# A change to a kernel

A Trainium2 kernel in raw Bass. Each change is traced through the code before it is run; then its result is given, and at the end why.

## The inputs

From the reference program:

~~~python
kernel_name = 'mk_adj_resnorm_d2_adj_r2_2d63a9'
~~~

The reference program's inputs, by name, type and shape:

~~~text
x: float32 [3327, 128]
adj: float32 [3327, 3327]
L0_gnn_W1: float32 [64, 128]
L0_gnn_W2: float32 [64, 64]
L0_gnn_W3: float32 [64, 128]
L0_gnn_U1: float32 [2, 128, 128]
L0_gnn_U2: float32 [2, 128, 128]
L0_gnn_ln_g: float32 [128]
L0_gnn_ln_b: float32 [128]
L1_gnn_gat_W: float32 [3, 128, 128]
L1_gnn_gat_a: float32 [3, 256, 1]
L1_gnn_edge_Wih: float32 [384, 128]
L1_gnn_edge_Whh: float32 [384, 128]
L1_gnn_edge_bih: float32 [384]
L1_gnn_edge_bhh: float32 [384]
L1_gnn_node_Wih: float32 [384, 128]
L1_gnn_node_Whh: float32 [384, 128]
L1_gnn_node_bih: float32 [384]
L1_gnn_node_bhh: float32 [384]
~~~

## The kernel

This version passes the check below. Parts that the changes do not touch are left out, as marked.

~~~python
from contextlib import ExitStack
import concourse.bass as bass
from concourse import mybir
F32 = mybir.dt.float32
I32 = mybir.dt.int32
BF16 = mybir.dt.bfloat16
ALU = mybir.AluOpType
ACT = mybir.ActivationFunctionType
AX = mybir.AxisListType
P = 128
NEG = -9.0e15
EPS = 1e-5
# ... lines 13 to 19 left out
SEG = (256, 64)
FINE_SEG = 16
ROUND_SEG = 128
SORTED = 48
# ... lines 24 to 27 left out
    def sb(name, shape, dt=F32):
        return ctx.enter_context(nc.sbuf_tensor(name, shape, dt))
    def ps(name, shape, dt=F32):
        return ctx.enter_context(nc.psum_tensor(name, shape, dt))
    def sem(name):
        return ctx.enter_context(nc.semaphore(name))
# ... lines 34 to 45 left out
def load_flag(eng, w, flag, regs):
    for q in range(4):
        eng.reg_load(regs[q], w["flag_int"][32 * q:32 * q + 1, 0:1])
# ... lines 49 to 56 stand in the diff
    while side ** 3 < times:
        side += 1
    with eng.If(eng.snap(flag) > least):
        with eng.Fori(0, side):
# ... lines 61 to 73 left out
        self.width = width
        self.scalars = sb("scalars", [P, len(self.NAMES), 2])
        n_fine = -(-width // FINE_SEG)
        self.fine = sb("cand", [P, n_fine, 8])
        self.cand = [self.fine[:, k * (n_fine // 2):(k + 1) * (n_fine // 2), :] for k in range(2)]
# ... lines 79 to 93 left out
        self.work = sb("work", [P, width + 8])
# ... lines 95 to 114 left out
        def tops(k):
            return self.cand[k][:, 0:n_seg, :].rearrange("p a b -> p (a b)")
# ... lines 117 to 127 left out
    def begin(self, eng, tiles=2):
# ... lines 129 to 132 left out
        both, one = self.both, self.one
        last, tau = self.sorted[:, :, SORTED - 1], self.sorted[:, :, SORTED]
        tops = [self.sorted[:, k, 0:SORTED] for k in range(2)]
# ... lines 136 to 165 left out
        width = cand[0].shape[1]
# ... lines 167 to 175 left out
        step = FIRST_STEP
# ... lines 177 to 229 left out
    def end(self, eng, both_ways, tiles=2, spills=False):
# ... lines 231 to 286 left out
        cand = self.round_cand[:, :, :].rearrange("p a b -> p (a b)")
        work, spare = self.work[:, 0:self.width], self.work[:, 0:n_seg * 8]
# ... lines 289 to 305 left out
        step = FIRST_STEP
# ... lines 307 to 382 left out
        eng.match_replace(out=self.work[:, :], in_to_replace=self.hits[:, k, 8 * n:8 * n + 8], in_values=src,
                          imm_value=BIG_E)
    def drop_ties(self, eng, k):
        eng.match_replace(out=self.work[:, ::-1], in_to_replace=self.drops[:, k, :], in_values=self.work[:, ::-1],
                          imm_value=-1.0)
# ... lines 388 to 391 left out
    def select(self, eng, k, e_pad, kind, flag, regs, both_ways, found=False):
# ... lines 393 to 450 left out
def layer0(nc, d, dims, H, ident):
    N, NP, T = dims
    PAIRS = T // 2
    CH = 512
    SEGS = [-(-NP // g) for g in SEG]
# ... lines 456 to 469 stand in the diff
        adj = [sb(f"adj{i}", [P, NP]) for i in range(2)]
# ... lines 471 to 483 stand in the diff
        inv_sums = sb("inv_sums", [P, T])
# ... lines 485 to 491 stand in the diff
        accR, taken, accA = rows_bank[:, 0:P + 1], taken_bank[:, 0:P + 1], small_bank[:, 3 * P:4 * P]
        xz = ps("xz", [P, 4, P])
        xt, zp = xz[:, 0:2, :], xz[:, 2:4, :]
        flagT = small_bank[0:1, 0:2 * P].rearrange("p (k n) -> p k n", k=2)
        slots = small_bank[:, 2 * P:2 * P + 4]
        place_banks = lg + tr
# ... lines 498 to 507 stand in the diff
        qs_ready, qs_free = sem("l0_qs_ready"), sem("l0_qs_free")
        lg_ready, lg_free = sem("l0_lg_ready"), sem("l0_lg_free")
# ... lines 510 to 518 left out
        zA_ready, zsA_ready = sem("l0_zA_ready"), sem("l0_zsA_ready")
        addedA = sem("l0_addedA")
# ... lines 521 to 525 left out
        taken_h1_ready, taken_q_made = sem("l0_taken_h1_ready"), sem("l0_taken_q_made")
        taken_q_ready = sem("l0_taken_q_ready")
# ... lines 528 to 531 left out
# ... lines 532 to 538 stand in the diff
            return (p + step * PAIRS) * 2 + slot
        def over_pairs(eng, pair, tail=1):
            with eng.Fori(0, (PAIRS - tail) // 2) as pp:
# ... lines 542 to 547 stand in the diff
        def units_of(p, hop):
            if at(p, TURN):
# ... lines 550 to 553 left out
# ... lines 554 to 581 stand in the diff
                            eng.wait_ge(adj_free, seq(hop, q, k) + 1)
                            eng.dma_start(adj[k][:, :], d["adjT"][bass.ds((q * 2 + k) * P, P), :]).then_inc(adj_loaded[k], 16)
                eng.wait_ge(addedA, 2 * PAIRS)
                eng.wait_ge(addedR, UNITS)
            @block.gpsimd
# ... lines 587 to 613 stand in the diff
                        eng.sem_inc(addedA, 1)
# ... lines 615 to 625 left out
                    def add_rows(u, hop):
                        q = u - hop * PAIRS
                        eng.wait_ge(zsR_ready, u + 1)
                        eng.tensor_tensor(H[:, bass.ds(q * 2, 2), :], H[:, bass.ds(q * 2, 2), :], zsR[:, :, :], ALU.add)
                        eng.drain()
                        eng.sem_inc(addedR, 1)
                    def pair(p, b, rest):
# ... lines 633 to 638 stand in the diff
                        eng.wait_ge(w_ready, seq(step, p, 0))
# ... lines 640 to 661 left out
                    def make_grid():
                        eng.memset(upto, 0.0)
# ... lines 664 to 669 stand in the diff
                        eng.affine_select(out=upto, in_=upto, compare_op=ALU.is_gt, fill=1.0, base=0,
# ... lines 671 to 681 stand in the diff
# ... lines 682 to 684 left out
            def _(eng):
# ... lines 686 to 714 stand in the diff
                    def rows(u, hop):
                        xf = XR[0] if hop == 0 else XR[2]
                        for k in range(2):
# ... lines 718 to 722 left out
                            for j in range(T):
                                mm = eng.matmul(accR[:, :], adj[k][:, j * P:(j + 1) * P], xf[:, j, :],
# ... lines 725 to 747 left out
                    def make_grid():
                        eng.wait_ge(grid_ready, 1)
                        eng.matmul(small_bank[:, 0:P], ones, upto, start=True, stop=True)
                        eng.matmul(small_bank[:, P:P + 1], upto, ones[:, 0:1], start=True, stop=True)\
                           .then_inc(grid_made, 1)
                        eng.wait_ge(grid_copied, 1)
                        eng.matmul(taken, hot[0], XR[0][:, 0, :], start=True, stop=False)
                    def take_rows(p):
                        eng.wait_ge(slots_ready, p + 1)
                        for k in range(2):
                            mm = eng.matmul(taken, hot[k],
# ... lines 759 to 761 left out
                    def project_taken():
                        eng.wait_ge(taken_copied, 1)
                        eng.wait_ge(zsA_ready, turn_of(step, PAIRS - 1) + 1)
                        eng.wait_ge(zsR_ready, LATE[0][0])
                        eng.transpose(xt[:, 0, :], taken_rows[:, 0:P], ident[:, :]).then_inc(taken_turned, 1)
# ... lines 767 to 773 stand in the diff
                        eng.wait_ge(xTA_ready, turn_of(step, PAIRS) + 1)
                        eng.matmul(zp[:, 0, :], xT[:, 0, :], UT[:, 1, step, :], start=True, stop=True).then_inc(zA_ready, 1)
                    def place_taken():
                        eng.wait_ge(home_ready, 1)
                        eng.wait_ge(lg_free, 2 + chunk(step, PAIRS, 0, NC - 1) + 1)
# ... lines 779 to 813 left out
                    def attend(p, b, k):
                        for c in range(NC + 1):
                            attend_part(p, b, k, c)
                    def turn_attended(p):
                        eng.wait_ge(rowA_ready, seq(step, p, 1) + 2)
                        eng.wait_ge(zsA_ready, turn_of(step, p) + 1)
                        for k in range(2):
                            mm = eng.transpose(xt[:, k, :], rowA[k][:, :], ident[:, :])
                        mm.then_inc(xtA_ready, 1)
                    def update(p):
# ... lines 824 to 854 stand in the diff
                            turn_rows(u, s)
                            update_rows(u, hop)
                    def pair_with_rows(p, b, rest, hop, next_hop):
# ... lines 858 to 880 left out
                    def late_rows():
                        rows(LATE[0][0], 1)
                        rows(LATE[1][0], 1)
                        eng.wait_ge(zsA_ready, turn_of(step, PAIRS - 1) + 2)
                        update_all_rows(LATE[0:1], 1)
# ... lines 886 to 908 stand in the diff
                        turn_flags(0)
# ... lines 910 to 916 stand in the diff
            def _(eng):
                eng.sem_inc(lg_free, 2)
                eng.sem_inc(rowA_ready, 1)
# ... lines 920 to 936 stand in the diff
                    def exps(p, b, k):
                        eng.wait_ge(negmax_ready, seq(step, p, k) + 1)
                        eng.activation(e[b][k][:, 0:N], e[b][k][:, 0:N], ACT.Exp, bias=negmax[k],
                                       accum_out=total[k])
                    def exp_tops(p):
                        eng.wait_ge(tops_ready, turn_of(step, p) + 1)
                        if at(p, PAIRS):
                            tops = find.fine[:, :, :].rearrange("p a b -> p (a b)")
                            eng.activation(tops, tops, ACT.Exp, bias=negmax[0])
                        for k in range(0 if at(p, PAIRS) else 2):
                            tops = (find.sorted[:, k, :] if step == 0 else
                                    find.cand[k][:, 0:SEGS[1], :].rearrange("p a b -> p (a b)"))
                            eng.activation(tops, tops, ACT.Exp, bias=negmax[k])
                        eng.drain()
                        eng.sem_inc(e_ready, 1)
# ... lines 952 to 986 left out
                    def copy_attended(p, b, k):
                        for c in range(NC):
                            copy_weights(p, k, c)
                        copy_row(p, b, k)
                    def copy_turned_attended(p):
                        eng.wait_ge(xtA_ready, turn_of(step, p) + 1)
                        eng.activation(xT[:, :, :], xt, ACT.Copy).then_inc(xTA_ready, 1)
                    def copy_update(p):
# ... lines 995 to 1002 stand in the diff
                            copy_weights(p, 0, c)
                        copy_row(p, b, 0)
                        for c in range(NC):
                            copy_weights(p, 1, c)
                            if rest and c == 2:
                                exps(p + 1, 1 - b, 1)
                            if rest and c == 3:
# ... lines 1010 to 1021 stand in the diff
                    def copy_taken():
                        eng.wait_ge(taken_ready, PAIRS)
                        eng.activation(taken_rows, taken, ACT.Copy).then_inc(taken_copied, 1)
                        eng.wait_ge(taken_turned, 1)
                        eng.activation(taken_T, xt[:, 0, :], ACT.Copy).then_inc(taken_T_ready, 1)
                        eng.wait_ge(taken_h1_made, 1)
# ... lines 1028 to 1034 stand in the diff
                            copy_update_rows(u)
                    def exps_of(p, b):
                        exps(p, b, 0)
                        exps(p, b, 1)
                        exp_tops(p)
# ... lines 1040 to 1051 stand in the diff
                            copy_logits(p + 2, b, 0)
                            copy_logits(p + 2, b, 1)
                        if rest:
# ... lines 1055 to 1071 left out
                    def copy_updated_taken():
                        eng.wait_ge(xtA_ready, turn_of(step, PAIRS) + 1)
# ... lines 1074 to 1119 stand in the diff
                        eng.tensor_scalar(negmax[k], rowmax[k], -1.0, None, ALU.mult).then_inc(negmax_ready, 1)
# ... lines 1121 to 1150 left out
                        eng.tensor_tensor(find.both("slot"), slots[:, 0:2], spilled, ALU.mult)
# ... lines 1152 to 1155 left out
                            eng.tensor_scalar(hot[k], slot_no, find.one("slot", k), None, ALU.is_equal)
# ... lines 1157 to 1164 left out
                    def select(p, b, k):
                        find.select(eng, k, e[b][k][:, :], kinds[k], flag, regs, step == 1,
                                    found=step == 1 and not at(p, PAIRS))
                        if step == 1:
                            eng.tensor_tensor(kept[k], kept[k], find.one("blank" if at(p, PAIRS) else "spilled", k),
                                              ALU.add)
                            eng.drain()
                        eng.reciprocal(inv_kept[b][k], kept[k]).then_inc(w_ready, 1)
# ... lines 1173 to 1177 left out
                    def pair(p, b, rest):
                        search(p)
                        read_flags(p)
                        select(p, b, 0)
                        if rest:
                            tops(p + 1, 1 - b, 0)
                        select(p, b, 1)
                        if rest:
                            tops(p + 1, 1 - b, 1)
                            give_tops()
# ... lines 1188 to 1219 left out
                        eng.sem_inc(home_ready, 1)
# ... lines 1221 to 1227 stand in the diff
                        eng.tensor_scalar(negmax[0], rowmax[0], -1.0, None, ALU.mult).then_inc(negmax_ready, 1)
# ... lines 1229 to 1240 left out
                        eng.wait_ge(flagT_ready, turn_of(step, PAIRS) + 1)
# ... lines 1242 to 1248 stand in the diff
                            eng.wait_ge(placed, c + 1)
# ... lines 1250 to 1257 stand in the diff
                    else:
                        number_rows()
                        over_pairs_with_rows(eng, pair_with_rows, ahead=0)
                        taken_batch()
def normalize_and_sum(nc, d, dims, H, ident, diag, epm, negs):
    N, NP, T = dims
# ... lines 1264 to 1266 left out
    NC = -(-T // 4)
    with ExitStack() as ctx:
        sb, ps, sem = scope(nc, ctx)
# ... lines 1270 to 1282 left out
        WT = sb("gat_WT_s", [P, HEADS, P])
# ... lines 1284 to 1299 left out
        loaded, stored = sem("g_loaded"), sem("g_stored")
# ... lines 1301 to 1371 left out
                def project():
                    eng.wait_ge(hT_ready, NC)
                    eng.wait_ge(v_ready, 1)
                    for j in range(T):
                        mm = eng.matmul(yp[:, j, :], hT[:, j * P:(j + 1) * P],
                                        V[:, :, :].rearrange("p a b -> p (a b)"), start=True, stop=True)
                    mm.then_inc(y_summed, 1)
# ... lines 1379 to 1514 left out
def attention(nc, d, dims, H, ident, epm, negs):
    N, NP, T = dims
    HEADS = 3
    PAIRS = T // 2
    NC = -(-NP // 512)
    PER_PAIR = 2 * HEADS * NC
    BANKS = 6
    RING = 6
    LEAD = BANKS - 1
    order = [(k, h) for k in range(2) for h in range(HEADS)]
    with ExitStack() as ctx:
        sb, ps, sem = scope(nc, ctx)
# ... lines 1527 to 1532 left out
        W = sb("gat_W_s", [P, HEADS, P])
# ... lines 1534 to 1548 left out
        loaded = sem("a_loaded")
# ... lines 1550 to 1571 left out
        def seq(p, n):
            return p * 2 * HEADS + n
        def chunk(p, g):
            return p * PER_PAIR + g
        def over_pairs(eng, pair):
            pair(0, True, False)
            with eng.Fori(1, PAIRS - 1) as p:
                pair(p, False, False)
            pair(PAIRS - 1, False, True)
# ... lines 1581 to 1654 left out
                def project(p, n):
                    k, h = order[n]
                    if h == HEADS - 1:
                        t = p * 2 + k
                        eng.wait_ge(rowsT_ready, seq(p, n) + 1)
                        eng.wait_ge(sup_copied, t)
                        for g in range(HEADS):
                            mm = eng.matmul(sup, W[:, g, :], rowsT[:, g, :],
                                            start=(g == 0), stop=(g == HEADS - 1))
                        mm.then_inc(sup_ready, 1)
# ... lines 1665 to 1720 left out
                def pair(p, first, last):
                    for n in range(len(order)):
                        before = None if first and n == 0 else (p, n - 1) if n else (p - 1, len(order) - 1)
                        if before is not None:
                            copy_rows(*before)
                        if n + 2 < len(order) or not last:
                            exp(p, n + 2)
                        if before is not None:
                            copy_turned(*before)
# ... lines 1730 to 1800 left out
                def pair(p, first, last):
                    for n in range(len(order)):
                        if n + 2 < len(order) or not last:
                            logits(p, n + 2, first and n == 0)
                        inverse(p, n)
                        weigh(p, n, first)
# ... lines 1807 to 1809 left out
def gates_and_output(nc, d, dims, H, ident, diag):
    N, NP, T = dims
    CH = 512
    NC = -(-NP // CH)
    UNITS = 2 * NC
    with ExitStack() as ctx:
        sb, ps, sem = scope(nc, ctx)
        hT = sb("o_hT", [P, NP])
        support = [sb(f"o_support{g}", [P, NP]) for g in range(2)]
        OT = sb("o_OT", [P, NP])
# ... lines 1820 to 1844 left out
        def cols(c):
            return slice(c * CH, c * CH + width(c))
# ... lines 1847 to 1990 left out
def program(nc, d, dims):
    N, NP, T = dims
    with ExitStack() as ctx:
        sb, ps, sem = scope(nc, ctx)
        H = sb("H", [P, T, P])
# ... lines 1996 to 2003 left out
def kernel(x, adj, L0_gnn_W1, L0_gnn_W2, L0_gnn_W3, L0_gnn_U1, L0_gnn_U2, L0_gnn_ln_g, L0_gnn_ln_b,
# ... lines 2005 to 2010 left out
    N, D = x.shape
    T = -(-N // P)
    T += T % 2
    NP = T * P
# ... lines 2015 to 2043 left out
~~~

## The check

Each version is built for the chip and then run in the instruction-level simulator with its race detector on. The run must end, and the outputs must be finite and agree with the reference within bounds. A version can fail by a data race, a semaphore race, a deadlock, NaN or inf, wrong values, a read of memory that it has not written, or a refusal by the build. The simulator fills memory that was never written with NaN and refuses most reads of bytes that still belong to an earlier tile.

## Change 1, to the kernel above

~~~diff
--- before.py
+++ after.py
@@ -49,8 +49,8 @@
     eng.reg_alu(flag, regs[0], regs[1], ALU.max)
     eng.reg_alu(flag, flag, regs[2], ALU.max)
     eng.reg_alu(flag, flag, regs[3], ALU.max)
-def segment_tops(eng, src, width, cand, seg):
-    for n in range(-(-width // seg)):
+def segment_tops(eng, src, width, cand, seg, begun=0):
+    for n in range(begun, -(-width // seg)):
         eng.max(cand[:, n, :], src[:, n * seg:min((n + 1) * seg, width)])
 def while_over(eng, flag, least, times, body):
     side = 1
@@ -456,14 +456,15 @@
     NC = -(-NP // CH)
     DA = d["W2T"].shape[0]
     PROJ = 3 * NC
-    STEP_CH = PROJ + T * NC
+    FIRST_PROJ = NC + 2
+    WHOLE = NC - 1
     UNITS = 2 * PAIRS
     TURN = PAIRS // 2
     def cols(c, end=NP):
         return slice(c * CH, min((c + 1) * CH, end))
     with ExitStack() as ctx:
         sb, ps, sem = scope(nc, ctx)
-        qT = sb("qT", [DA, NP])
+        qT = sb("qT", [P, NP])
         kT = sb("kT", [P, NP])
         XT = sb("XT", [P, NP])
         XR = [sb(f"XR{i}", [P, T, P + 1]) for i in range(3)]
@@ -471,13 +472,14 @@
         e = [[sb(f"e{b}{k}", [P, NP + 8]) for k in range(2)] for b in range(2)]
         wT = [sb(f"wT{i}", [P, CH]) for i in range(2)]
         find = Search(sb, NP)
-        h1 = find.work[0:DA, 0:NP]
+        h1 = XR[2][0:DA, :, :].rearrange("p a n -> p (a n)")[:, 0:NP]
+        half_of = (slice(0, DA), slice(DA, 2 * DA))
         rowmax, negmax, total, kept = (
             [find.one(n, k) for k in range(2)] for n in ("rowmax", "negmax", "total", "kept"))
         inv_kept = [[find.one(f"inv_kept{b}", k) for k in range(2)] for b in range(2)]
         W1T = sb("W1T", [P, DA])
-        W2T = sb("W2T", [DA, DA])
-        W3T = sb("W3T", [P, DA])
+        W2T = sb("W2T", [DA, 2 * DA])
+        W3T = sb("W3T", [P, 2 * DA])
         UT = sb("UT", [P, 2, 2, P])
         qs = [sb(f"qs{i}", [P, P]) for i in range(2)]
         gate, pool_gate = sb("gate", [P, 1]), sb("pool_gate", [P, 1])
@@ -485,7 +487,7 @@
         rawR = [[sb(f"rawR{s}{k}", [P, P + 1]) for k in range(2)] for s in range(2)]
         rowA = [sb(f"rowA{k}", [P, P]) for k in range(2)]
         xT = sb("xT", [P, 2, P])
-        zsR, zsA = sb("zsR", [P, 2, P]), sb("zsA", [P, 2, P])
+        zsR, zsA = XT[:, 13 * P:15 * P].rearrange("p (a n) -> p a n", a=2), sb("zsA", [P, 2, P])
         lg = [ps(f"lg{i}", [P, CH]) for i in range(2)]
         tr = [ps(f"tr{i}", [P, CH]) for i in range(2)]
         rows_bank, small_bank, taken_bank = (ps(n, [P, CH]) for n in ("accR", "small", "taken"))
@@ -498,10 +500,13 @@
         upto, ones = XT[:, 0:P], XT[:, P:2 * P]
         grid, slot_no, row_no = XT[:, 2 * P:3 * P + 1], XT[:, 2 * P:3 * P], XT[:, 3 * P:3 * P + 1]
         hot = [XT[:, (4 + k) * P:(5 + k) * P] for k in range(2)]
+        next_h = XT[0:DA, 11 * P:13 * P]
         taken_rows, taken_T, taken_h1 = XT[:, 6 * P:7 * P + 1], XT[:, 8 * P:9 * P], XT[0:DA, 9 * P:10 * P]
         row_in_tile = XT[:, 10 * P:10 * P + T]
-        home = e[1][1][:, 0:NP]
-        loaded = sem("l0_loaded")
+        home = e[0][1][:, 0:NP]
+        xt_loaded, in_loaded, rows_loaded = sem("l0_xt_loaded"), sem("l0_in_loaded"), sem("l0_rows_loaded")
+        h_copied = sem("l0_h_copied")
+        kq_made, kq_copied = sem("l0_kq_made"), sem("l0_kq_copied")
         consts, zeroed = sem("l0_consts"), sem("l0_zeroed")
         adj_loaded = [sem(f"l0_adj_loaded{i}") for i in range(2)]
         adj_free = sem("l0_adj_free")
@@ -532,7 +537,6 @@
         xtR_ready, xTR_ready = sem("l0_xtR_ready"), sem("l0_xTR_ready")
         zR_ready, zsR_ready = sem("l0_zR_ready"), sem("l0_zsR_ready")
         addedR = sem("l0_addedR")
-        N_LOADS = 8
         def turn_of(step, p):
             return p + step * PAIRS
         def seq(step, p, slot):
@@ -542,6 +546,13 @@
                 pair(pp * 2, 0, tail)
                 pair(pp * 2 + 1, 1, tail)
             for p in range((PAIRS - tail) // 2 * 2, PAIRS):
+                pair(p, p % 2, PAIRS - 1 - p)
+        def first_apart(eng, pair):
+            pair(0, 0, 3)
+            with eng.Fori(0, (PAIRS - 3) // 2) as pp:
+                pair(pp * 2 + 1, 1, 3)
+                pair(pp * 2 + 2, 0, 3)
+            for p in range(PAIRS - 2, PAIRS):
                 pair(p, p % 2, PAIRS - 1 - p)
         def at(p, n):
             return isinstance(p, int) and p == n
@@ -554,28 +565,37 @@
         LATE = [(u, u % 2) for u in range(UNITS - 3, UNITS)]
         def over_pairs_with_rows(eng, pair, ahead=1):
             with eng.Fori(0, (TURN - ahead) // 2) as pp:
-                pair(pp * 2, 0, 3, 0, 0)
-                pair(pp * 2 + 1, 1, 3, 0, 0)
+                pair(pp * 2, 1, 3, 0, 0)
+                pair(pp * 2 + 1, 0, 3, 0, 0)
             for p in range((TURN - ahead) // 2 * 2, TURN + 1):
-                pair(p, p % 2, 3, 0, 1 if p == TURN else 0)
+                pair(p, (p + 1) % 2, 3, 0, 1 if p == TURN else 0)
             with eng.Fori(0, (PAIRS - TURN - 3) // 2) as pp:
-                pair(pp * 2 + TURN + 1, (TURN + 1) % 2, 3, 1, 1)
-                pair(pp * 2 + TURN + 2, TURN % 2, 3, 1, 1)
+                pair(pp * 2 + TURN + 1, TURN % 2, 3, 1, 1)
+                pair(pp * 2 + TURN + 2, (TURN + 1) % 2, 3, 1, 1)
             for p in range(TURN + 1 + (PAIRS - TURN - 3) // 2 * 2, PAIRS):
-                pair(p, p % 2, PAIRS - 1 - p, 1, None)
+                pair(p, (p + 1) % 2, PAIRS - 1 - p, 1, None)
         def chunk(step, p, slot, c):
-            return step * STEP_CH + PROJ + (p * 2 + slot) * NC + c
+            base = PROJ + step * T * NC
+            if step == 0 and (at(p, 0) or at(p, 1)):
+                base = FIRST_PROJ
+            if step == 1 and at(p, 0):
+                return base + (slot * WHOLE + c if c < WHOLE else 2 * WHOLE + slot)
+            return base + (p * 2 + slot) * NC + c
+        def bank(step, p, slot, c):
+            return chunk(step, p if isinstance(p, int) else 2, slot, c) % 2
         with nc.Block() as block:
             @block.sync
             def _(eng):
-                eng.dma_start(XR[0][:, :, 0:P], d["x_rows"]).then_inc(loaded, 16)
-                eng.dma_start(H[:, :, :], d["x_rows"]).then_inc(loaded, 16)
-                eng.dma_start(XT[:, :], d["x_t"]).then_inc(loaded, 16)
-                eng.dma_start(W1T[:, :], d["W1T"]).then_inc(loaded, 16)
-                eng.dma_start(W2T[:, :], d["W2T"]).then_inc(loaded, 16)
-                eng.dma_start(W3T[:, :], d["W3T"]).then_inc(loaded, 16)
-                eng.dma_start(UT[:, 0, :, :], d["U1T"]).then_inc(loaded, 16)
-                eng.dma_start(UT[:, 1, :, :], d["U2T"]).then_inc(loaded, 16)
+                for h in half_of:
+                    eng.dma_start(W3T[:, h], d["W3T"]).then_inc(xt_loaded, 16)
+                eng.dma_start(XT[:, :], d["x_t"]).then_inc(xt_loaded, 16)
+                eng.dma_start(W1T[:, :], d["W1T"]).then_inc(in_loaded, 16)
+                for h in half_of:
+                    eng.dma_start(W2T[:, h], d["W2T"]).then_inc(in_loaded, 16)
+                eng.dma_start(XR[0][:, :, 0:P], d["x_rows"]).then_inc(rows_loaded, 16)
+                eng.dma_start(H[:, :, :], d["x_rows"]).then_inc(rows_loaded, 16)
+                eng.dma_start(UT[:, 0, :, :], d["U1T"]).then_inc(rows_loaded, 16)
+                eng.dma_start(UT[:, 1, :, :], d["U2T"]).then_inc(rows_loaded, 16)
                 for hop in range(2):
                     with eng.Fori(0, PAIRS) as q:
                         for k in range(2):
@@ -587,27 +607,26 @@
             def _(eng):
                 eng.sem_inc(hop_done, 2)
                 eng.memset(ident[:, :], 0.0)
-                for k in (0, 2):
-                    eng.memset(XR[k][:, :, P:P + 1], 1.0)
+                eng.memset(XR[0][:, :, P:P + 1], 1.0)
                 eng.drain()
                 eng.affine_select(out=ident[:, :], in_=ident[:, :], compare_op=ALU.not_equal, fill=1.0,
                                   base=0, pattern=[[-1, P]], channel_multiplier=1)
                 eng.drain()
                 eng.sem_inc(consts, 1)
-                eng.wait_ge(loaded, 16 * N_LOADS)
+                eng.wait_ge(rows_loaded, 16 * 4)
                 for step in range(2):
-                    eng.wait_ge(lg_free, 2 + step * STEP_CH + PROJ)
+                    def give_q_of(st, p, k):
+                        eng.wait_ge(qs_free, seq(st, p, k) + 1)
+                        eng.tensor_copy(qs[k][half_of[st], :], qT[half_of[st], bass.ds((p * 2 + k) * P, P)])
+                        eng.drain()
+                        eng.sem_inc(qs_ready, 1)
                     def give_q(p, k):
-                        eng.wait_ge(qs_free, seq(step, p, k) + 1)
-                        eng.tensor_copy(qs[k][0:DA, :], qT[:, bass.ds((p * 2 + k) * P, P)])
-                        eng.drain()
-                        eng.sem_inc(qs_ready, 1)
+                        give_q_of(step, p, k)
                     def give_attended(p):
                         if step == 0:
                             eng.wait_ge(xTA_ready, turn_of(step, p) + 1)
                             for k in range(2):
                                 eng.tensor_copy(XR[1][:, bass.ds(p * 2 + k, 1), 0:P], rowA[k][:, :].unsqueeze(1))
-                            eng.tensor_copy(XT[:, bass.ds(p * 2 * P, 2 * P)], xT[:, :, :].rearrange("p a n -> p (a n)"))
                         eng.wait_ge(zsA_ready, turn_of(step, p) + 2)
                         eng.tensor_tensor(H[:, bass.ds(p * 2, 2), :], H[:, bass.ds(p * 2, 2), :], zsA[:, :, :], ALU.add)
                         eng.drain()
@@ -633,6 +652,10 @@
                         if rest >= 2:
                             give_q(p + 2, 0)
                             give_q(p + 2, 1)
+                        if at(p, PAIRS - 1):
+                            eng.wait_ge(kq_copied, 1)
+                            give_q_of(1, 0, 0)
+                            give_q_of(1, 0, 1)
                         give_attended(p)
                     def find_marks(p):
                         eng.wait_ge(flags_ready, turn_of(step, p) + 1)
@@ -664,6 +687,7 @@
                         eng.memset(ones, 1.0)
                         for k in range(2):
                             eng.memset(hot[k], 0.0)
+                        eng.memset(XR[2][:, :, P:P + 1], 1.0)
                         for t in range(T):
                             eng.memset(XR[1][:, t, P:P + 1], float(t * P))
                         eng.drain()
@@ -671,11 +695,17 @@
                                           pattern=[[-1, P]], channel_multiplier=1)
                         eng.drain()
                         eng.sem_inc(grid_ready, 1)
-                    if step == 1:
+                    if step == 0:
+                        eng.wait_ge(lg_free, 2 + FIRST_PROJ)
+                        for p in range(2):
+                            give_q(p, 0)
+                            give_q(p, 1)
+                        eng.wait_ge(lg_free, 2 + chunk(0, 2, 0, 0))
+                    else:
                         make_grid()
-                    for p in range(2):
-                        give_q(p, 0)
-                        give_q(p, 1)
+                        eng.wait_ge(kq_copied, PAIRS)
+                        give_q(1, 0)
+                        give_q(1, 1)
                     if step == 0:
                         over_pairs(eng, pair, tail=3)
                     else:
@@ -686,29 +716,31 @@
                 eng.sem_inc(adj_free, 2)
                 eng.sem_inc(qs_free, 2)
                 eng.sem_inc(wT_free, 2)
-                eng.wait_ge(loaded, 16 * N_LOADS)
-                eng.wait_ge(consts, 1)
-                eng.wait_ge(zeroed, 1)
                 for step in range(2):
                     xa = XR[0] if step == 0 else XR[1]
-                    def project(which, lhsT, rhs, c):
-                        n = step * STEP_CH + which * NC + c
+                    def project(n, lhsT, rhs):
                         eng.wait_ge(lg_free, n + 1)
                         eng.matmul(lg[n % 2][0:DA, 0:rhs.shape[1]], lhsT, rhs, start=True, stop=True)\
                            .then_inc(lg_ready, 1)
-                    def logit(p, k, c):
+                    def logit_of(st, p, k, c):
                         if c == 0 and at(p, PAIRS):
                             eng.wait_ge(taken_q_ready, 1)
                         elif c == 0:
-                            eng.wait_ge(qs_ready, seq(step, p, k) + 1)
-                        bank = chunk(step, 0, k, c) % 2
+                            eng.wait_ge(qs_ready, seq(st, p, k) + 1)
                         sl = cols(c, N)
-                        eng.wait_ge(lg_free, chunk(step, p, k, c) + 1)
-                        eng.matmul(lg[bank][:, 0:sl.stop - sl.start], qs[k][:, :], kT[:, sl],
-                                   start=True, stop=True).then_inc(lg_ready, 1)
+                        eng.wait_ge(lg_free, chunk(st, p, k, c) + 1)
+                        eng.matmul(lg[bank(st, p, k, c)][:, 0:sl.stop - sl.start], qs[k][half_of[st], :],
+                                   kT[half_of[st], sl], start=True, stop=True).then_inc(lg_ready, 1)
                         if c == NC - 1:
                             eng.drain()
                             eng.sem_inc(qs_free, 1)
+                    def logit(p, k, c):
+                        logit_of(step, p, k, c)
+                    def next_logit(p, k, c):
+                        if not at(p, PAIRS - 1):
+                            logit_of(0, p + 2, k, c)
+                        elif c < WHOLE:
+                            logit_of(1, 0, k, c)
                     def logits(p, k):
                         for c in range(NC):
                             logit(p, k, c)
@@ -767,7 +799,7 @@
                         eng.wait_ge(taken_T_ready, 1)
                         eng.matmul(zp[0:DA, 0, :], W1T[:, :], taken_T, start=True, stop=True).then_inc(taken_h1_made, 1)
                         eng.wait_ge(taken_h1_ready, 1)
-                        eng.matmul(zp[0:DA, 1, :], W2T[:, :], taken_h1, start=True, stop=True).then_inc(taken_q_made, 1)
+                        eng.matmul(zp[:, 1, :], W2T[:, :], taken_h1, start=True, stop=True).then_inc(taken_q_made, 1)
                     def update_taken():
                         eng.wait_ge(rowA_ready, seq(step, PAIRS, 0) + 2)
                         eng.transpose(xt[:, 0, :], rowA[0][:, :], ident[:, :]).then_inc(xtA_ready, 1)
@@ -824,31 +856,50 @@
                         eng.wait_ge(xTA_ready, turn_of(step, p) + 1)
                         for k in range(2):
                             mm = eng.matmul(zp[:, k, :], xT[:, k, :], UT[:, 1, step, :], start=True, stop=True)
-                        mm.then_inc(zA_ready, 1)
+                        if step == 1:
+                            mm.then_inc(zA_ready, 1)
+                    def project_h(p):
+                        eng.matmul(xz[0:DA, 0:2, :].rearrange("p a n -> p (a n)"), W1T[:, :],
+                                   xT[:, :, :].rearrange("p a n -> p (a n)"), start=True, stop=True).then_inc(zA_ready, 1)
+                    def project_kq(p):
+                        eng.wait_ge(zsA_ready, turn_of(step, p) + 2)
+                        eng.wait_ge(h_copied, p + 1)
+                        eng.matmul(xz[:, 2:4, :].rearrange("p a n -> p (a n)"), W3T[:, :],
+                                   xT[:, :, :].rearrange("p a n -> p (a n)"), start=True, stop=True)
+                        eng.matmul(xz[:, 0:2, :].rearrange("p a n -> p (a n)"), W2T[:, :], next_h,
+                                   start=True, stop=True).then_inc(kq_made, 1)
                     def pair(p, b, rest):
+                        ahead = rest >= 2 or at(p, PAIRS - 1)
                         for c in range(NC - 2):
                             attend_part(p, b, 0, c)
-                        if rest >= 2:
-                            logit(p + 2, 0, 0)
-                            logit(p + 2, 0, 1)
+                            if c == 1 and not at(p, 0):
+                                project_kq(p - 1)
+                        if at(p, PAIRS - 1):
+                            eng.wait_ge(kq_copied, p)
+                        if ahead:
+                            next_logit(p, 0, 0)
+                            next_logit(p, 0, 1)
                         for c in range(NC - 2, NC + 1):
                             attend_part(p, b, 0, c)
                         attend_part(p, b, 1, 0)
                         for c in range(1, NC - 1):
                             attend_part(p, b, 1, c)
-                            if rest >= 2 and c + 1 < NC:
-                                logit(p + 2, 0, c + 1)
+                            if ahead and c + 1 < NC:
+                                next_logit(p, 0, c + 1)
                         for c in range(NC - 1, NC + 1):
                             attend_part(p, b, 1, c)
-                        if rest >= 2:
-                            logit(p + 2, 1, 0)
+                        if ahead:
+                            next_logit(p, 1, 0)
                         if rest:
                             turn_flags(p + 1)
-                        if rest >= 2:
+                        if ahead:
                             for c in range(1, NC):
-                                logit(p + 2, 1, c)
+                                next_logit(p, 1, c)
+                        if not at(p, 0):
+                            eng.wait_ge(kq_copied, p)
                         turn_attended(p)
                         update(p)
+                        project_h(p)
                     def update_all_rows(units, hop):
                         for u, s in units:
                             eng.wait_ge(zsR_ready, u)
@@ -886,23 +937,38 @@
                         rows(LATE[2][0], 1)
                         update_all_rows(LATE[1:3], 1)
                         eng.wait_ge(zsR_ready, UNITS)
-                    eng.wait_ge(addedA, step * PAIRS)
-                    for c in range(NC):
-                        project(0, W1T[:, :], XT[:, cols(c)], c)
-                    for c in range(NC):
-                        eng.wait_ge(lg_free, 2 + step * STEP_CH + c + 1)
-                        project(1, W2T[:, :], h1[:, cols(c)], c)
-                    for c in range(NC):
-                        project(2, W3T[:, :], XT[:, cols(c)], c)
-                    eng.wait_ge(lg_free, 2 + step * STEP_CH + PROJ)
-                    for p in range(2):
-                        logits(p, 0)
-                        logits(p, 1)
-                        if step == 1 and p == 0:
-                            make_grid()
+                    if step == 0:
+                        eng.wait_ge(xt_loaded, 16 * 3)
+                        for c in range(NC):
+                            project(c, W3T[:, 0:DA], XT[:, cols(c)])
+                        eng.wait_ge(in_loaded, 16 * 3)
+                        project(NC, W1T[:, :], XT[:, cols(0)])
+                        eng.wait_ge(lg_free, 2 + NC + 1)
+                        project(NC + 1, W2T[:, 0:DA], h1[:, cols(0)])
+                        eng.wait_ge(lg_free, 2 + FIRST_PROJ)
+                        for p in range(2):
+                            logits(p, 0)
+                            logits(p, 1)
+                        for c in range(1, NC):
+                            project(chunk(0, 1, 1, NC - 1) + c, W1T[:, :], XT[:, cols(c)])
+                        for c in range(1, NC):
+                            eng.wait_ge(lg_free, 2 + chunk(0, 1, 1, NC - 1) + c + 1)
+                            project(chunk(0, 1, 1, NC - 1) + NC - 1 + c, W2T[:, 0:DA], h1[:, cols(c)])
+                        eng.wait_ge(consts, 1)
+                        eng.wait_ge(zeroed, 1)
+                        eng.wait_ge(rows_loaded, 16 * 4)
+                    else:
+                        eng.wait_ge(kq_copied, PAIRS)
+                        logit(0, 0, NC - 1)
+                        logit(0, 1, NC - 1)
+                        make_grid()
+                        logits(1, 0)
+                        logits(1, 1)
+                        eng.wait_ge(addedA, PAIRS)
                     if step == 0:
                         turn_flags(0)
-                        over_pairs(eng, pair, tail=3)
+                        first_apart(eng, pair)
+                        project_kq(PAIRS - 1)
                     else:
                         for u, s in units_of(0, 0):
                             rows(u, 0)
@@ -910,7 +976,7 @@
                         over_pairs_with_rows(eng, pair_with_rows)
                         late_rows()
                         turn_flags(PAIRS)
-                        attend(PAIRS, 1, 0)
+                        attend(PAIRS, 0, 0)
                         update_taken()
                         place_taken()
             @block.scalar
@@ -920,17 +986,33 @@
                 eng.sem_inc(accR_read, 1)
                 eng.sem_inc(zsA_ready, 1)
                 for step in range(2):
-                    def project(which, dst, c):
-                        n = step * STEP_CH + which * NC + c
+                    def project(n, dst, c):
                         eng.wait_ge(lg_ready, n + 1)
                         sl = cols(c)
                         eng.activation(dst[:, sl], lg[n % 2][0:DA, 0:sl.stop - sl.start], ACT.Copy)\
                            .then_inc(lg_free, 1)
+                    def copy_logit_of(st, p, b, k, c):
+                        sl = cols(c, N)
+                        eng.wait_ge(lg_ready, chunk(st, p, k, c) + 1)
+                        eng.activation(e[b][k][:, sl], lg[bank(st, p, k, c)][:, 0:sl.stop - sl.start],
+                                       ACT.Copy).then_inc(lg_free, 1)
                     def copy_logit(p, b, k, c):
-                        sl = cols(c, N)
-                        eng.wait_ge(lg_ready, chunk(step, p, k, c) + 1)
-                        eng.activation(e[b][k][:, sl], lg[chunk(step, 0, k, c) % 2][:, 0:sl.stop - sl.start],
-                                       ACT.Copy).then_inc(lg_free, 1)
+                        copy_logit_of(step, p, b, k, c)
+                    def copy_next_logit(p, b, k, c):
+                        if not at(p, PAIRS - 1):
+                            copy_logit_of(0, p + 2, b, k, c)
+                        elif c < WHOLE:
+                            copy_logit_of(1, 0, 1, k, c)
+                    def copy_h(p):
+                        eng.activation(next_h, xz[0:DA, 0:2, :].rearrange("p a n -> p (a n)"), ACT.Copy)\
+                           .then_inc(h_copied, 1)
+                    def copy_kq(p):
+                        own = bass.ds(p * 2 * P, 2 * P)
+                        eng.wait_ge(kq_made, p + 1)
+                        eng.activation(kT[half_of[1], own], xz[half_of[1], 2:4, :].rearrange("p a n -> p (a n)"),
+                                       ACT.Copy)
+                        eng.activation(qT[half_of[1], own], xz[half_of[1], 0:2, :].rearrange("p a n -> p (a n)"),
+                                       ACT.Copy).then_inc(kq_copied, 1)
                     def copy_logits(p, b, k):
                         for c in range(NC):
                             copy_logit(p, b, k, c)
@@ -995,8 +1077,11 @@
                         eng.wait_ge(zA_ready, turn_of(step, p) + 1)
                         eng.activation(zsA[:, :, :], zp, ACT.Copy).then_inc(zsA_ready, 1)
                     def pair(p, b, rest):
+                        ahead = rest >= 2 or at(p, PAIRS - 1)
                         for c in range(NC - 2):
                             copy_weights(p, 0, c)
+                            if c == 1 and not at(p, 0):
+                                copy_kq(p - 1)
                         if rest:
                             exps(p + 1, 1 - b, 0)
                         for c in range(NC - 2, NC):
@@ -1010,12 +1095,14 @@
                                 exp_tops(p + 1)
                             if c == NC - 1:
                                 copy_row(p, b, 1)
-                            if rest >= 2:
-                                copy_logit(p + 2, b, 0, c)
-                        if rest >= 2:
-                            copy_logits(p + 2, b, 1)
+                            if ahead:
+                                copy_next_logit(p, b, 0, c)
+                        if ahead:
+                            for c in range(NC):
+                                copy_next_logit(p, b, 1, c)
                         copy_turned_attended(p)
                         copy_update(p)
+                        copy_h(p)
                     def copy_grid():
                         eng.wait_ge(grid_made, 1)
                         eng.activation(grid, small_bank[:, 0:P + 1], ACT.Copy).then_inc(grid_copied, 1)
@@ -1028,7 +1115,7 @@
                         eng.activation(taken_h1, zp[0:DA, 0, :], ACT.Copy).then_inc(taken_h1_ready, 1)
                         eng.wait_ge(taken_q_made, 1)
                         eng.wait_ge(qs_free, seq(step, PAIRS, 0) + 1)
-                        eng.activation(qs[0][0:DA, :], zp[0:DA, 1, :], ACT.Copy).then_inc(taken_q_ready, 1)
+                        eng.activation(qs[0][half_of[1], :], zp[half_of[1], 1, :], ACT.Copy).then_inc(taken_q_ready, 1)
                     def copy_updated_rows(units):
                         for u, s in units:
                             copy_turned_rows(u)
@@ -1040,12 +1127,12 @@
                     def pair_with_rows(p, b, rest, hop, next_hop):
                         if at(p, PAIRS - 1):
                             copy_taken()
-                            copy_logits(PAIRS, 1, 0)
+                            copy_logits(PAIRS, 0, 0)
                         copy_attended(p, b, 0)
                         for c in range(NC):
                             copy_weights(p, 1, c)
                             if at(p, PAIRS - 1) and c == 4:
-                                exps(PAIRS, 1, 0)
+                                exps(PAIRS, 0, 0)
                                 exp_tops(PAIRS)
                         copy_row(p, b, 1)
                         if rest >= 2:
@@ -1074,46 +1161,57 @@
                         eng.activation(xT[:, 0, :], xt[:, 0, :], ACT.Copy).then_inc(xTA_ready, 1)
                         eng.wait_ge(zA_ready, turn_of(step, PAIRS) + 1)
                         eng.activation(zsA[:, 0, :], zp[:, 0, :], ACT.Copy).then_inc(zsA_ready, 1)
-                    for which, dst in enumerate((h1, qT, kT[0:DA, :])):
+                    if step == 0:
                         for c in range(NC):
-                            project(which, dst, c)
-                    for k in range(2):
-                        copy_logits(0, 0, k)
-                    if step == 1:
+                            project(c, kT[0:DA, :], c)
+                        project(NC, h1, 0)
+                        project(NC + 1, qT[0:DA, :], 0)
+                        for k in range(2):
+                            copy_logits(0, 0, k)
+                        for k in range(2):
+                            exps(0, 0, k)
+                        exp_tops(0)
+                        for k in range(2):
+                            copy_logits(1, 1, k)
+                        for c in range(1, NC):
+                            project(chunk(0, 1, 1, NC - 1) + c, h1, c)
+                        for c in range(1, NC):
+                            project(chunk(0, 1, 1, NC - 1) + NC - 1 + c, qT[0:DA, :], c)
+                    else:
+                        for k in range(2):
+                            copy_logit(0, 1, k, NC - 1)
                         copy_grid()
-                    for k in range(2):
-                        exps(0, 0, k)
-                    exp_tops(0)
-                    for k in range(2):
-                        copy_logits(1, 1, k)
+                        for k in range(2):
+                            exps(0, 1, k)
+                        exp_tops(0)
+                        for k in range(2):
+                            copy_logits(1, 0, k)
                     if step == 0:
-                        over_pairs(eng, pair, tail=3)
+                        first_apart(eng, pair)
+                        copy_kq(PAIRS - 1)
                     else:
                         copy_rows(0, 0, 0)
                         copy_rows(1, 1, 0)
-                        exps_of(1, 1)
+                        exps_of(1, 0)
                         over_pairs_with_rows(eng, pair_with_rows)
                         copy_late_rows()
-                        copy_attended(PAIRS, 1, 0)
+                        copy_attended(PAIRS, 0, 0)
                         copy_updated_taken()
             @block.vector
             def _(eng):
                 flag = eng.alloc_register("round_flag")
                 kinds = [eng.alloc_register(f"tile_flag{k}") for k in range(2)]
                 regs = [eng.alloc_register(f"group_flag{q}") for q in range(4)]
-                eng.memset(kT[DA:P, :], 0.0)
-                for k in range(2):
-                    eng.memset(qs[k][DA:P, :], 0.0)
                 find.set_constants(eng)
                 for tile in e[0] + e[1]:
                     eng.memset(tile[:, N:NP + 8], 0.0)
                 eng.drain()
                 eng.sem_inc(zeroed, 1)
                 for step in range(2):
-                    def tops(p, b, k):
+                    def tops(p, b, k, begun=0):
                         eng.wait_ge(lg_free, 2 + chunk(step, p, k, NC - 1) + 1)
                         eng.memset(gate[:, :], 0.0)
-                        segment_tops(eng, e[b][k][:, 0:N], N, find.cand[k], SEG[step])
+                        segment_tops(eng, e[b][k][:, 0:N], N, find.cand[k], SEG[step], begun)
                         eng.drain()
                         eng.tensor_reduce(rowmax[k], find.cand[k][:, 0:SEGS[step], 0], AX.X, ALU.max)
                         eng.drain()
@@ -1221,7 +1319,7 @@
                     def taken_batch():
                         eng.wait_ge(lg_free, 2 + chunk(step, PAIRS, 0, NC - 1) + 1)
                         eng.memset(gate[:, :], 0.0)
-                        segment_tops(eng, e[1][0][:, 0:N], N, find.fine, FINE_SEG)
+                        segment_tops(eng, e[0][0][:, 0:N], N, find.fine, FINE_SEG)
                         eng.drain()
                         eng.tensor_reduce(rowmax[0], find.fine[:, :, 0], AX.X, ALU.max)
                         eng.drain()
@@ -1242,7 +1340,7 @@
                         eng.tensor_reduce(find.flag_int[:, 0:1], flagT[:, 0, :], AX.X, ALU.max)
                         eng.drain()
                         eng.reg_load(kinds[0], find.flag_int[0:1, 0:1])
-                        select(PAIRS, 1, 0)
+                        select(PAIRS, 0, 0)
                         eng.wait_ge(addedA, 2 * PAIRS)
                         eng.wait_ge(addedR, UNITS)
                         for c in range(NC):
@@ -1250,8 +1348,16 @@
                             own = H[:, c * 4:min(c * 4 + 4, T), :].rearrange("p a n -> p (a n)")
                             eng.tensor_tensor(own, own, place_banks[c % 4][:, 0:own.shape[1]], ALU.add)\
                                .then_inc(placed_read, 1)
-                    tops(0, 0, 0)
-                    tops(0, 0, 1)
+                    if step == 0:
+                        tops(0, 0, 0)
+                        tops(0, 0, 1)
+                    else:
+                        ready = WHOLE * CH
+                        for k in range(2):
+                            eng.wait_ge(lg_free, 2 + chunk(1, 0, k, WHOLE - 1) + 1)
+                            segment_tops(eng, e[1][k][:, 0:ready], ready, find.cand[k], SEG[1])
+                        for k in range(2):
+                            tops(0, 1, k, begun=ready // SEG[1])
                     give_tops()
                     if step == 0:
                         over_pairs(eng, pair)
~~~

### Trace

**Step 1. The diff, hunk by hunk.**
- `segment_tops` gains `begun`.
- `STEP_CH` goes; `FIRST_PROJ`, `WHOLE` come; `qT` becomes 128 partitions.
- `h1` moves from `find.work` to `XR[2]`; W2T and W3T are doubled to 2·DA columns; `zsR` and `next_h` become XT slices; `home` becomes `e[0][1]`.
- `loaded` splits into three semaphores; `h_copied`, `kq_made`, `kq_copied` are new.
- `first_apart`; flipped `b` in `over_pairs_with_rows`; new `chunk` and `bank`.
- Sync: new load order. GpSimd: XR[2] ones column moved, XT copy removed, `give_q_of`.
- Tensor: `project_h`, `project_kq`, `next_logit`, new prologues.
- Scalar: matching copies. Vector: kT/qs memsets removed, split first tops of step 1.

**Step 2. Sizes.** The inputs give N = 3327, so T = 26; the numbers below take a smaller T. An assumed T = 22 gives NP = 2816, NC = 6, PAIRS = 11, TURN = 5, PROJ = 18, FIRST_PROJ = 8, WHOLE = 5. `half_of[1]` and `zp[:, 1, :]` need DA = 64. New XT slices end at 15·P = 1920, inside XT. Flattened XR[2] gives 22·129 = 2838 columns, enough for `h1`. SBUF shrinks: zsR saves 1024 bytes and the weights add 512.

**Step 3. Do the chunk numbers run without a gap?** Step 0 on tensor: kT 0..5, h1 6, qT 7; logits of pairs 0 and 1 are 8..31. The later h1 projections use 31 + c = 32..36, then qT uses 36 + c = 37..41. Pair 2 starts at 18 + 24 = 42. Pair 10 ends at 18 + 126 + 5 = 149. Step 1 base is 150: whole chunks 150..154 and 155..159, last chunks 160 and 161, pair 1 at 162. Scalar copies in the same order. For a loop index `bank` uses p = 2; since p·2·NC is even, parity agrees. The sequence is contiguous.

**Step 4. Does a loop index of 0 or 1 defeat `at`?** Tensor and scalar reach only p + 2 >= 3 inside `first_apart`, pair 0 being apart. Vector still uses `over_pairs`, so its first trip calls `tops(1, ...)` with a runtime index. It then waits 2 + 35 + 1 = 38 and 2 + 41 + 1 = 44, instead of 28 and 34. Is that reachable? Scalar copies through chunk 41 before its pair loop, giving exactly 44. Those projections never need vector's pair-1 tops. Scalar's earlier `exps(0, 0, k)` is fed by `tops(0, 0, k)` with an integer p, waiting 16 and 22. An over-wait, not a cycle.

**Step 5. Early reads of step 0.** `xt_loaded` 48 covers both W3T halves and XT; `in_loaded` 48 covers W1T and both W2T halves; `rows_loaded` 64 covers XR[0], H and UT. Each wait is for the whole total. The qT projection of chunk 0 waits lg_free 9, which means h1 chunk 0 is copied. GpSimd waits 10 and reads tiles 0..3, columns 0:512, which chunk 7 wrote. Later h1 reads wait 34 + c, exactly the copy of chunk 31 + c. `give_q(2, ...)` sits behind 44.

**Step 6. h1 inside XR[2].** The starting memset of XR[2] is gone. `make_grid` writes the ones column afterwards, on GpSimd, which has passed lg_free 44, so all W2T reads of h1 are finished. Tensor meets `grid_ready` before rows of step 1. The h1 residue in columns 0:P would have to be overwritten by hop 0's results; those writes are in lines left out, but their data path is untouched.

**Step 7. The xz bank in step 0.** Pair p: transposes fill xt, scalar copies it (`xTA_ready`), tensor writes zp and then `project_h` writes xz[0:64, 0:2]. Only `project_h` increments zA_ready, so scalar cannot read zp while tensor writes the bank. Scalar then does zsA and next_h. `project_kq(p)` waits zsA_ready p + 2 and h_copied p + 1: scalar is out of the bank. `copy_kq` waits kq_made p + 1; the two matmuls complete in order by the Trainium skill's TensorE page. The next transposes, `turn_attended(p + 1)`, wait kq_copied >= p + 1. No bank conflict is left. K = 128 and K = 64 matmuls both begin at row 0, so they are not disjoint row tiles.

**Step 8. xT and next_h overwritten too soon?** xT of p + 1 is written after xtA_ready, whose transpose follows `project_kq(p)` on tensor. `copy_h(p + 1)` waits zA_ready from `project_h(p + 1)`, also later than that read. At pair 0, next_h overwrites x_t columns, but all XT projections precede `project_h(0)`.

**Step 9. The last pair of step 0.** Tensor waits kq_copied 10, so pairs 0..9 are in kT: 20 tiles, 2560 columns, exactly WHOLE·CH. Scalar makes `copy_kq(9)` after weight chunk 1, which tensor has already served. GpSimd's `give_q_of(1, 0, k)` needs qs_free 23 and 24; two initial and 22 tiles give 24. qs_ready reaches 23 and 24 as wanted. Copies go into e[1], last used by pair 9, whose transposes scalar has consumed. If hidden GpSimd `pair_with_rows` called `pair`, the give would repeat; those lines are left out.

**Step 10. Step 1's start.** kq_copied 11 comes from the trailing `copy_kq(10)`, fed by `project_kq(10)`. Tensor issues 160 and 161, which free qs to 25 and 26, as `give_q(1, k)` needs. GpSimd's `make_grid` comes first and waits on nothing tensor withholds. Scalar copies the last chunks, then the grid, then exps. No cycle appears.

**Step 11. Split tops.** Vector waits 157 and 162 for columns 0:2560, then starts at segment 40 after 163 and 164. Scalar's late writes lie in 2560:N. Drains stand before `tensor_reduce`. Both passes use `find.cand[k]`, and step-0 selects precede them on vector.

**Step 12. Buffer parity.** In step 1 pair 0 has b = 1, pair 5 b = 0, loop pairs 6 and 7 b = 1 and 0, pair 10 b = 1. The extra batch uses e[0][0] and `home` e[0][1]; all printed calls say `PAIRS, 0, 0`.

**Step 13. Operands and removed zeros.** Logits now take 64 partitions of both operands, at 0 or 64, both legal row starts; no unwritten half is read. The taken q copy reads and writes partitions 64..127. Two row tiles never meet in one lg bank, since lg_free lies between them.

**Step 14. `copy_kq` has one increment for two activations.** The kT write carries none, and there is no drain, unlike `exp_tops`. ScalarE's queue is strict FIFO per the Trainium skill, and the increment sits on the later engine instruction. The skill does not spell out completion order between two ACTIVATEs, so a small doubt stays.

**Step 15. Weighing.** No certain fault was met. The riskiest access is the early step-1 logit reading kT's upper half while pair 10 is in progress; `eng.wait_ge(kq_copied, p)` closes it. Remaining risk: the undrained copy in `copy_kq` and the unseen lines. The forecast is a pass.

Verdict before the run: it passes the check (chance of passing: 82 in 100).

### Result

The version passed the check. It also gave the right result on a Trainium2 chip.

## Why change 1 passed

A near version failed with a data race:

~~~text
PsumBankConflict: PSUM bank conflict (core 0): Activation READ(xz) and the earlier PE WRITE(xz) both use PSUM bank 7, partitions 0-31, and nothing orders them: the earlier instruction is PE instruction #176 and engine Activation is only synchronized with PE instructions through #175.
Prior Instruction I-1442 :  PE Matmult out=[dt.float32@xz_set:[[512, 64], [1, 256]]] in=[dt.float32@xT_set:[[256, 128], [1, 256]], dt.float32@W1T_set:[[64, 128], [1, 64]]] start_tensor_calc=True stop_tensor_calc=True tile_size=(128, 64) tile_position=(0, 0)  update:S[l0_h_made]++1
[cut]
~~~

From that version to this one (the hunks that bear on the fault; 6 others are left out):

~~~diff
--- before.py
+++ after.py
@@ -857,13 +857,14 @@
                         for k in range(2):
                             mm = eng.matmul(zp[:, k, :], xT[:, k, :], UT[:, 1, step, :], start=True, stop=True)
-                        mm.then_inc(zA_ready, 1)
+                        if step == 1:
+                            mm.then_inc(zA_ready, 1)
                     def project_h(p):
                         eng.matmul(xz[0:DA, 0:2, :].rearrange("p a n -> p (a n)"), W1T[:, :],
-                                   xT[:, :, :].rearrange("p a n -> p (a n)"), start=True, stop=True).then_inc(h_made, 1)
+                                   xT[:, :, :].rearrange("p a n -> p (a n)"), start=True, stop=True).then_inc(zA_ready, 1)
                     def project_kq(p):
                         eng.wait_ge(zsA_ready, turn_of(step, p) + 2)
+                        eng.wait_ge(h_copied, p + 1)
                         eng.matmul(xz[:, 2:4, :].rearrange("p a n -> p (a n)"), W3T[:, :],
-                                   xT[:, :, :].rearrange("p a n -> p (a n)"), start=True, stop=True).then_inc(kq_made, 1)
-                        eng.wait_ge(h_copied, p + 1)
+                                   xT[:, :, :].rearrange("p a n -> p (a n)"), start=True, stop=True)
                         eng.matmul(xz[:, 0:2, :].rearrange("p a n -> p (a n)"), W2T[:, :], next_h,
                                    start=True, stop=True).then_inc(kq_made, 1)
@@ -1004,13 +1005,11 @@
                             copy_logit_of(1, 0, 1, k, c)
                     def copy_h(p):
-                        eng.wait_ge(h_made, p + 1)
                         eng.activation(next_h, xz[0:DA, 0:2, :].rearrange("p a n -> p (a n)"), ACT.Copy)\
                            .then_inc(h_copied, 1)
                     def copy_kq(p):
                         own = bass.ds(p * 2 * P, 2 * P)
-                        eng.wait_ge(kq_made, p * 2 + 1)
+                        eng.wait_ge(kq_made, p + 1)
                         eng.activation(kT[half_of[1], own], xz[half_of[1], 2:4, :].rearrange("p a n -> p (a n)"),
-                                       ACT.Copy).then_inc(kq_copied, 1)
-                        eng.wait_ge(kq_made, p * 2 + 2)
+                                       ACT.Copy)
                         eng.activation(qT[half_of[1], own], xz[half_of[1], 0:2, :].rearrange("p a n -> p (a n)"),
                                        ACT.Copy).then_inc(kq_copied, 1)
~~~

The easiest place to break was PSUM bank `xz` in step 0. The tensor engine writes `zp` in `update(p)`, then `project_h(p)` writes `xz[0:DA, 0:2, :]` in the same bank, while scalar waits for `zA_ready` to read `zp`. This version increments `zA_ready` in step 0 only on the `project_h` matmul (`if step == 1:` guards the other increment), so scalar enters the bank after both writes.

In the near version, `update`'s last matmul carried `zA_ready` and `project_h` carried `h_made`. The message names PE #176, the W1T matmul with `S[l0_h_made]++1`, against an Activation READ(xz) synchronized only through #175. That read is likely the `zsA` copy in `copy_update`, which ran before `copy_h` waited for `h_made`.

`project_kq` had the same shape: `kq_made` after the W3T matmul let scalar read `xz` while the W2T matmul wrote it. Not run separately. Now `h_copied` is waited for before both matmuls, and a single `kq_made` follows both.

The rule, from the PSUM skill page and the message: two engines on one bank and quadrant collide even at different columns, so order must cover the bank.

The trace in hindsight. The forecast was right. Step 7 decided it: "Only `project_h` increments zA_ready, so scalar cannot read zp while tensor writes the bank", together with the waits in `project_kq`; the near version's message confirms that this was the live risk. The run settles in the simulator step 14's doubt about the kT copy without its own increment, and step 9's about a repeated give; the chip run gave the right result too. Steps 6 and 9 leaned partly on left-out lines, and the numbers assumed T = 22.

To carry over. When a matmul is added after one whose increment lets another engine read the same PSUM bank and quadrant, check that the increment sits on the last write to them, not on the last write to the columns read, or that the added matmul waits until that read is done.
